# A change to a kernel

A Trainium2 kernel in Tile. Each change is traced through the code before it is run; then its result is given, and at the end why.

## The inputs

From the reference program:

~~~python
kernel_name = 'mk_flamingo_gated_d1_seqx_r2_7afba2'
~~~

The reference program's inputs, by name, type and shape:

~~~text
x: float32 [8, 512, 1024]
ctx_2048: float32 [8, 512, 1024]
mask_Bx1x2048_fk1: float32 [8, 1, 1024]
g_xattn: float32 [1]
g_ffn: float32 [1]
L0_xattn_Wq: float32 [512, 512]
L0_xattn_bq: float32 [512]
L0_xattn_Wk: float32 [512, 512]
L0_xattn_bk: float32 [512]
L0_xattn_Wv: float32 [512, 512]
L0_xattn_bv: float32 [512]
L0_ffn_input2: float32 [1024, 1024]
L0_ffn_scale: float32 []
L0_ffn_scale1: float32 []
~~~

## The kernel

This version passes the check below. Parts that the changes do not touch are left out, as marked.

~~~python
from contextlib import ExitStack
import concourse.bass as bass
import concourse.tile as tile
from concourse import mybir
from concourse.masks import make_identity
from concourse._compat import with_exitstack
F32 = mybir.dt.float32
FR = mybir.dt.float32r
BF = mybir.dt.bfloat16
I32 = mybir.dt.int32
AF = mybir.ActivationFunctionType
ALU = mybir.AluOpType
AX = mybir.AxisListType
PSUM = bass.MemoryType.PSUM
DRAM = bass.MemoryType.DRAM
NB, C, T, H, D = 8, 512, 1024, 16, 32
NG = 4
HG = 4
EPS = 1e-5
BIG = 1000.0
KS = 101
KM = 103
# ... lines 23 to 28 stand in the diff
        -39, -38, -36, -34, -33, -31, -29, -27, -24, -22,
    ),
    "f": (-19, -14, -13),
# ... lines 32 to 37 stand in the diff
def late_heads(b):
    return [i for i in range(HG) if early_tiles(b, i) < 4]
@with_exitstack
def tile_gated_xattn_ffn(
    ctx: ExitStack,
    tc: tile.TileContext,
    x: bass.AP,
    src: bass.AP,
    mask: bass.AP,
# ... lines 47 to 58 left out
):
    nc = tc.nc
    isq = 1.0 / (D ** 0.5)
    ET = mybir.EngineType
    ctx.enter_context(tc.manual_schedule(engines={ET.PE, ET.Activation, ET.DVE, ET.Pool}))
    const = ctx.enter_context(tc.tile_pool(name="const", bufs=1))
    dram = ctx.enter_context(tc.tile_pool(name="dram", bufs=1, space=DRAM))
    qhd = [dram.tile([C, T], F32, name=f"qh{b}") for b in range(NB)]
    qld = [dram.tile([C, T], F32, name=f"ql{b}") for b in range(NB)]
# ... lines 68 to 75 stand in the diff
    ident = const.tile([128, 128], F32, name="ident")
    make_identity(nc, ident)
    identb = const.tile([128, 128], BF, name="identb")
    nc.vector.tensor_copy(identb, ident)
    ones = const.tile([128, D], F32, name="ones")
# ... lines 81 to 112 stand in the diff
        nc.sync.dma_start(out=kt[0:32, 0:n, :], in_=hs)
# ... lines 114 to 120 stand in the diff
        ls = qld[b][h0 * D:(h0 + n) * D, t0:t0 + tn].rearrange("(h d) t -> d h t", d=D)
        nc.sync.dma_start(out=qt[0:32, 0:n, :], in_=ls)
        nc.sync.dma_start(out=qt[32:64, 0:n, :], in_=hs)
# ... lines 124 to 130 stand in the diff
            t.bitcast(I32), y.bitcast(I32), 0x7F800000, None, ALU.bitwise_and
        )
        nc.vector.tensor_scalar(t, t, QSUB, RND, ALU.max, ALU.mult)
# ... lines 134 to 144 stand in the diff
        junk = actx.enter_context(tc.tile_pool(name="junk", bufs=1))
        vst = actx.enter_context(tc.tile_pool(name="vst", bufs=2))
        mep = actx.enter_context(tc.tile_pool(name="mep", bufs=1))
        sm = actx.enter_context(tc.tile_pool(name="sma", bufs=2))
        pp = actx.enter_context(tc.tile_pool(name="pp", bufs=3, space=PSUM))
        pq = actx.enter_context(tc.tile_pool(name="pq", bufs=2, space=PSUM))
        xc = {}
        tmb = {}
        xst = {}
        wt = {}
        bcol = {}
        def tm_load(b):
# ... lines 157 to 181 stand in the diff
            xst[b, c, h] = xr
        def px1(b, c, h):
            if h == 0:
                xst[b, c] = [sm.tile([128, 2, 6], F32, name="bst")]
            nc.vector.bn_stats(xst[b, c][0][:, h, :], xst[b, c, h])
        def px2(b, c):
            st = xst[b, c][0]
            mv = sm.tile([128, 2], F32, name="bmv")
            nc.vector.bn_aggr(mv, st.rearrange("p a b -> p (a b)"))
# ... lines 191 to 195 left out
            g.tensor_tensor(u, r, r, ALU.mult)
            g.tensor_tensor(u, u, ve, ALU.mult)
            g.tensor_scalar(u, u, -0.5, 1.5, ALU.mult, ALU.add)
            g.tensor_tensor(r, r, u, ALU.mult)
            g.tensor_tensor(nb, r, mv[:, 0:1], ALU.mult)
            g.tensor_scalar(nb, nb, -1.0, 0.0, ALU.mult, ALU.add)
            xst[b, c] += [r, nb]
        def px3(b, c, h):
            xs = xst[b, c, h]
# ... lines 205 to 211 stand in the diff
            t = xc["x", b, c, h]
            nc.gpsimd.tensor_tensor(
                t[:, 1, :], xst[b, c, h], t[:, 0, :].bitcast(F32), ALU.subtract
            )
        cst = {}
        def pc1(b, c, h):
            cr = craw.tile([128, 512], F32, name="cr")
# ... lines 219 to 225 stand in the diff
            t = xc["c", b, c, h]
# ... lines 227 to 237 stand in the diff
            for d, i in ((0, 0), (2, 1), (4, 1), (7, 2), (8, 2)):
                nc.vector.tensor_copy(mr[:, d, :], f[:, i, :])
            for d, s, i in ((1, 0, 0), (3, 2, 1), (9, 7, 2)):
                nc.vector.tensor_tensor(
                    mr[:, d, :], f[:, i, :], mr[:, s, :].bitcast(F32), ALU.subtract
                )
            nc.vector.memset(f[:, 0, :], BIG)
            nc.vector.memset(f[:, 1, :], 1.0)
# ... lines 246 to 267 stand in the diff
        def chain_mm(ch, ps, n0, n1):
            kind, b, o, h = ch
            for n in range(n0, n1):
                wi, xi = PASSES[n // 4]
                c = n % 4
                if kind == "v":
                    lhsT = xc["c", b, c, h][:, xi, bass.ts(o, 128)]
                    rhs = wt["v"][wi][:, c, :]
                else:
                    lhsT = wt[kind][wi][:, c, bass.ts(o, 128)]
                    rhs = xc["x" if kind == "q" else "c", b, c, h][:, xi, :]
                nc.tensor.matmul(
                    out=ps, lhsT=lhsT, rhs=rhs, start=(n == 0), stop=(n == 11)
                )
        evs = {}
        def ev1(ch, ps):
            kind, b, o, h = ch
            if kind == "v":
                full = vst.tile([128, 512], F32, name="vfull")
                nc.vector.tensor_tensor(full, ps, bvb, ALU.add)
                evs[ch] = full
            else:
                full = stg.tile([128, 512], F32, name="full")
# ... lines 291 to 295 left out
        def ev2(ch):
            kind, b, o, h = ch
            if kind == "v":
                j = 4 * h + o
                full = evs.pop(ch)
# ... lines 301 to 303 left out
            hi = stg.tile([128, 512], FR, name="hi")
            nc.scalar.copy(hi, evs[ch][0])
            evs[ch].append(hi)
        def ev3(ch):
            kind, b, o, h = ch
            full, hi = evs.pop(ch)
            lo = stg.tile([128, 512], FR, name="lo")
            nc.gpsimd.tensor_tensor(lo, full, hi.bitcast(F32), ALU.subtract)
            dh, dl = (qhd, qld) if kind == "q" else (khd, kld)
            nc.sync.dma_start(
                out=dh[b][bass.ts(o, 128), bass.ts(h, 512)], in_=hi.bitcast(F32)
            )
            nc.sync.dma_start(
# ... lines 317 to 396 stand in the diff
            todo.setdefault(i, []).append((fn, a))
# ... lines 398 to 456 stand in the diff
                chains += [("k", b, o, h) for o in range(4)]
                chains += [("v", b, o, h) for o in range(4)]
# ... lines 459 to 473 stand in the diff
    vp = ctx.enter_context(tc.tile_pool(name="vp", bufs=9))
    pt = ctx.enter_context(tc.tile_pool(name="pt", bufs=10))
    ap_ = ctx.enter_context(tc.tile_pool(name="acc", bufs=2))
    ap2 = ctx.enter_context(tc.tile_pool(name="acc2", bufs=1))
    tp_ = ctx.enter_context(tc.tile_pool(name="tail", bufs=1))
# ... lines 479 to 484 stand in the diff
    units = [(b, g, hf) for b in range(NB) for g in range(NG) for hf in range(2)]
    NU = len(units)
    NS = 8 * NU
    ktile = {}
    qtile = {}
    vt = {}
    xt = {}
    sched = {}
    def at(p, fn):
        sched.setdefault(p, []).append(fn)
    def run(s, pos):
        for fn in sched.pop(5 * s + pos, ()):
            fn()
    def load_unit(u):
        b, g, hf = units[u]
        if hf == 0:
            kt = kp.tile([KM, HG, T], F32, name="kt")
            load_k(kt, b, g * HG, HG)
            ktile[b, g] = kt
# ... lines 504 to 509 stand in the diff
        xt[b, g] = t
    def load_v(b, j):
        t = vp.tile([128, C], F32, name="vt")
        nc.sync.dma_start(out=t, in_=vd[b][bass.ts(j, 128), :])
        vt[b, j] = t
    def pre_atoms(u):
        b, g, hf = units[u]
        late = late_heads(b)
        cols = [(i, t) for i in late for t in range(early_tiles(b, i), 4)]
        nr = len(cols)
        box = {}
        def one(n, i, tt, sh):
            if "mx" not in box:
                box["mx"] = smb.tile([128, nr, 2], F32, name="mx")
            ps = p_pre.tile([128, 512], F32, name="ps_pre")
            nc.tensor.matmul(
                out=ps,
                lhsT=qtile[u][0:KS, i, bass.ts(tt, 128)].bitcast(FR),
                rhs=ktile[b, g][0:KS, i, bass.ts(sh, 512)].bitcast(FR),
                start=True,
                stop=True,
            )
            nc.vector.tensor_reduce(box["mx"][:, n, sh:sh + 1], ps, AX.X, ALU.max)
        def fin0():
            nm = smb.tile([128, nr], F32, name="nm")
            nc.vector.tensor_reduce(nm, box["mx"], AX.X, ALU.max, negate=True)
            box["nm"] = nm
        def fin1():
            tp = p_pre.tile([128, 512], F32, name="ps_pre")
            nc.tensor.transpose(tp[0:nr, 0:128], box["nm"], ident)
            box["tp"] = tp
        def fin2():
            tp = box["tp"]
            mh = smb.tile([16, 2, 128], FR, name="mh")
            nc.vector.tensor_copy(mh[0:nr, 0, :], tp[0:nr, 0:128])
            nc.vector.tensor_tensor(
                mh[0:nr, 1, :], tp[0:nr, 0:128], mh[0:nr, 0, :].bitcast(F32), ALU.subtract
            )
            r = 0
            for i in late:
                n = 4 - early_tiles(b, i)
                nc.sync.dma_start(
                    out=msd[b][g * HG + i, :, 512 * (hf + 1) - 128 * n:512 * (hf + 1)].rearrange(
                        "z (a c) -> a z c", c=128
                    ),
# ... lines 555 to 571 stand in the diff
    accs = {}
    rcs = {}
    def av_out(u):
        t = op_.tile([128, 512], F32, name="av_sb")
        nc.scalar.copy(t, avs_[u])
        avs_[u] = t
    def sums0(u):
        b, g, hf = units[u]
        ps = p_pre.tile([128, 512], F32, name="ps_pre")
        for i in late_heads(b):
            c0 = 128 * early_tiles(b, i)
# ... lines 583 to 589 stand in the diff
        rcs[u] = ps
    def sums1(u):
        b, g, hf = units[u]
        t = op_.tile([128, 512], F32, name="sm_sb")
        late = late_heads(b)
        if len(late) == HG:
            nc.scalar.copy(t, rcs[u])
        else:
            c0 = 128 * early_tiles(b, 1)
            nc.scalar.copy(t[D:2 * D, c0:], rcs[u][D:2 * D, c0:])
            nc.scalar.copy(t[2 * D:, :], rcs[u][2 * D:, :])
        for i in late:
            c0 = 128 * early_tiles(b, i)
# ... lines 603 to 607 left out
        hs = bass.ts(hf, 512)
# ... lines 609 to 615 left out
        b, g, hf = units[u]
# ... lines 617 to 636 left out
        b, g, hf = units[u]
# ... lines 638 to 657 left out
        nm, ve, r, u = (w[:, i:i + 1] for i in range(2, 6))
# ... lines 659 to 670 left out
        nc.scalar.activation(y, xt[b, g], AF.Identity, bias=nb, scale=r)
# ... lines 672 to 687 left out
    def trq(b, g):
        q1 = tails[b, g]
        ps = p_pre.tile([128, T], BF, name="ps_pre")
# ... lines 691 to 697 left out
    def ffn(b, g, nh):
        q1T = tails[b, g][0]
        ps = p_pre.tile([128, 512], F32, name="ps_pre")
        for k in range(8):
            nc.tensor.matmul(
                out=ps,
                lhsT=q1T[:, k, :],
                rhs=q2[:, k, bass.ts(nh, 512)],
# ... lines 706 to 708 left out
        tails[b, g][1] = ps
    def fin(b, g, nh):
        o = op_.tile([128, 512], F32, name="o")
        nc.vector.scalar_tensor_tensor(
# ... lines 713 to 738 stand in the diff
            for p, f in zip(PB["f"], (f0, f1, f2)):
                at(c0 + p, f)
        if u + 2 < NU:
            at(c0, lambda u=u: load_unit(u + 2))
        if hf == 0:
            at(c0 + 90, lambda b=b, g=g: load_x(b, g))
# ... lines 745 to 749 left out
        if hf == 1:
# ... lines 751 to 754 left out
            ):
                at(c0 + PB[n], lambda f=f, p=p: f(*p))
            for z in range(3):
                at(c0 + PB["lq"][z], lambda z=z, p=p: ln2q(*p, z))
# ... lines 759 to 764 stand in the diff
        live = s < NS
        run(s, 0)
        new = None
# ... lines 768 to 774 stand in the diff
            if live:
                ps = p_qk.tile([128, 2, 512], F32, name="ps_qk")
                for i in range(2):
                    h = 2 * p + i
                    nc.tensor.matmul(
                        out=ps[:, i, :],
                        lhsT=ktile[b, g][0:KM, h, bass.ts(j, 128)].bitcast(FR),
                        rhs=qtile[u][0:KM, h, :].bitcast(FR),
# ... lines 783 to 785 left out
                P = pt.tile([128, 2, 512], F32, name="P")
                nc.scalar.activation(P, ps, AF.Exp)
                pts.append(P)
            run(s, 1 + p)
        def adds(j, pts, b, acc, first):
            for p in range(2):
                late = [i for i in (2 * p, 2 * p + 1) if early_tiles(b, i) < 4]
                if not late:
# ... lines 794 to 800 stand in the diff
                    first[p] = sl
                elif j == 1:
                    e = nc.vector if two else nc.gpsimd
# ... lines 804 to 811 stand in the diff
                    nc.gpsimd.tensor_tensor(dst, dst, sl, ALU.add)
        def av(j, pts, u, b, g):
            if j == 0:
                avs_[u] = p_av.tile([128, 512], F32, name="ps_av")
            for h in range(HG):
                nc.tensor.matmul(
                    out=avs_[u][bass.ts(h, D), :],
                    lhsT=vt[b, j][:, bass.ds((g * HG + h) * D, D)],
# ... lines 820 to 839 left out
def kernel(**inputs):
# ... lines 841 to 847 left out
    for name in _INS:
# ... lines 849 to 853 left out
        args.append(nc.dram_tensor(f"in_{name}_dram", a.shape, _mybir.dt.from_np(a.dtype), kind="ExternalInput").ap())
    for i, (shape, dtype) in enumerate(_OUTS):
        dt = _mybir.dt.from_np(_np.dtype(dtype))
        args.append(nc.dram_tensor(f"out_{i}_dram", shape, dt, kind="ExternalOutput").ap())
# ... lines 858 to 862 left out
~~~

## The check

Each version is built for the chip and then run in the instruction-level simulator with its race detector on. The run must end, and the outputs must be finite and agree with the reference within bounds. A version can fail by a data race, a semaphore race, a deadlock, NaN or inf, wrong values, a read of memory that it has not written, or a refusal by the build. The simulator fills memory that was never written with NaN and refuses most reads of bytes that still belong to an earlier tile. Tile gives a tile its slot at its first write; tiles of one tag take their slots in the order in which the code first writes them, while other ready work may be reordered; a deadlock over slots is found when the kernel is built.

## Change 1, to the kernel above

~~~diff
--- before.py
+++ after.py
@@ -23,6 +23,39 @@
 RND = 1.5 * 2.0 ** 20
 QSUB = 2.0 ** -6
 EARLY = (4, 2, 0, 0)
+P0 = {
+    "ld": (1, 8, 14, 10, 34, 64, 80, 58),
+    "wv": (1, 5, 9, 13),
+    "wq": (44, 50, 56, 62),
+    "ql": (24, 38, 52, 66, 80, 94, 108, 122),
+    "qa": (38, 52, 66, 80, 94, 108, 122, 136),
+    "qb": (44, 58, 72, 86, 100, 114, 128, 142),
+    "x1": (6, 12, 24, 30, 42, 48, 60, 66),
+    "x2": (14, 32, 50, 68),
+    "x3": (20, 26, 38, 44, 56, 62, 74, 80),
+    "x5": (24, 30, 42, 48, 60, 66, 78, 84),
+    "x6": (28, 34, 46, 52, 64, 70, 82, 88),
+    "xl": (0, 0, 4, 10, 22, 28, 40, 46),
+    "c3": (0, 0, 0, 0, 4, 16, 28, 40),
+    "c4": (0, 0, 0, 0, 8, 20, 32, 44),
+    "cl": (0, 0, 0, 0, 0, 4, 16, 28),
+}
+PA = {
+    "t": (2, 5),
+    "lag": 18,
+    "ex": 2,
+    "fin": (10, 12),
+    "ev": (2, 4, 6),
+    "x1": (-6, 0, 12, 18, 30, 36, 48, 54),
+    "x2": (2, 20, 38, 56),
+    "x3": (8, 14, 26, 32, 44, 50, 62, 68),
+    "x5": (12, 18, 30, 36, 48, 54, 66, 72),
+    "x6": (16, 22, 34, 40, 52, 58, 70, 76),
+    "xl": (-18, -12, 0, 6, 18, 24, 36, 42),
+    "c3": (-90, -78, -66, -54, -42, -30, -18, -6),
+    "c4": (-86, -74, -62, -50, -38, -26, -14, -2),
+    "cl": (-98, -86, -74, -62, -50, -38, -26, -14),
+}
 PB = {
     "atoms": (
         -59, -57, -54, -53, -51, -49, -48, -46, -44, -42,
@@ -32,6 +65,9 @@
     "av": 44, "s0": 58, "s1": 62, "s2": 79, "r0": 102, "r1": 107,
     "lm": 108, "ls": 112, "la": 113, "lb": 121, "lq": (127, 139, 144), "lc": 157,
     "tq": 168, "tc": 171, "ff": (188, 198), "fi": (191, 201),
+    "bg": (3, 16, 28),
+    "bx": 3,
+    "bj": (8, 12, 16, 20, 24),
 }
 def early_tiles(b, i):
     return EARLY[i]
@@ -68,8 +104,8 @@
     khd = [dram.tile([C, T], F32, name=f"kh{b}") for b in range(NB)]
     kld = [dram.tile([C, T], F32, name=f"kl{b}") for b in range(NB)]
     vd = [dram.tile([T, C], F32, name=f"v{b}") for b in range(NB)]
-    mqd = dram.tile([NB, 5, T], F32, name="mqd")
-    mkd = dram.tile([NB, 7, T], F32, name="mkd")
+    mqd = dram.tile([5, NB, T], F32, name="mqd")
+    mkd = dram.tile([7, NB, T], F32, name="mkd")
     msd = [dram.tile([H, 2, T], F32, name=f"ms{b}") for b in range(NB)]
     rsd = [dram.tile([H, T], F32, name=f"rs{b}") for b in range(NB)]
     rid = [dram.tile([H, T], F32, name=f"ri{b}") for b in range(NB)]
@@ -81,32 +117,28 @@
     nc.vector.memset(ones, 1.0)
     nhalf = const.tile([128, 1], F32, name="nhalf")
     nc.vector.memset(nhalf, -0.5)
-    def col(ap1, name):
-        t = const.tile([128, 1], F32, name=name)
-        nc.sync.dma_start(out=t, in_=ap1.partition_broadcast(128))
-        return t
-    tg = col(g_xattn, "tg")
-    tf = col(g_ffn, "tf")
-    sc = col(scale, "sc")
-    sc1 = col(scale1, "sc1")
-    nc.scalar.activation(tg, tg, AF.Tanh)
-    nc.scalar.activation(tf, tf, AF.Tanh)
-    rsc = const.tile([128, 1], F32, name="rsc")
-    nc.vector.reciprocal(rsc, sc)
-    nc.vector.tensor_tensor(tf, tf, rsc, ALU.mult)
-    rsc1 = const.tile([128, 1], F32, name="rsc1")
-    nc.vector.reciprocal(rsc1, sc1)
-    nc.vector.tensor_tensor(tf, tf, rsc1, ALU.mult)
     q2 = const.tile([128, T // 128, T], BF, name="q2")
     smc = const.tile([128, NB, T // 128], F32, name="smc")
-    nc.sync.dma_start(out=smc, in_=mask.rearrange("b o (j p) -> p (b o) j", p=128))
     tm64 = const.tile([64, NB * 2, 32], F32, name="tm64")
-    for i in range(HG):
-        nc.sync.dma_start(
-            out=tm64[bass.ts(i, 16)],
-            in_=mask.rearrange("b o (f a c) -> a (b o f) c", f=2, c=32),
-        )
-    nc.vector.tensor_scalar(tm64, tm64, tg[0:64], None, ALU.mult)
+    tg, tf, sc, sc1, rsc, rsc1 = (
+        const.tile([128, 1], F32, name=nm) for nm in ("tg", "tf", "sc", "sc1", "rsc", "rsc1")
+    )
+    def scal0():
+        for t, ap1 in ((tg, g_xattn), (tf, g_ffn), (sc, scale), (sc1, scale1)):
+            nc.sync.dma_start(out=t, in_=ap1.partition_broadcast(128))
+        for i in range(HG):
+            nc.sync.dma_start(
+                out=tm64[bass.ts(i, 16)],
+                in_=mask.rearrange("b o (f a c) -> a (b o f) c", f=2, c=32),
+            )
+    def scal1():
+        nc.scalar.activation(tg, tg, AF.Tanh)
+        nc.scalar.activation(tf, tf, AF.Tanh)
+        nc.vector.reciprocal(rsc, sc)
+        nc.vector.tensor_tensor(tf, tf, rsc, ALU.mult)
+        nc.vector.reciprocal(rsc1, sc1)
+        nc.vector.tensor_tensor(tf, tf, rsc1, ALU.mult)
+        nc.vector.tensor_scalar(tm64, tm64, tg[0:64], None, ALU.mult)
     def load_k(kt, b, h0, n):
         hs = khd[b][h0 * D:(h0 + n) * D, :].rearrange("(h d) t -> d h t", d=D)
         ls = kld[b][h0 * D:(h0 + n) * D, :].rearrange("(h d) t -> d h t", d=D)
@@ -114,7 +146,7 @@
         nc.sync.dma_start(out=kt[32:64, 0:n, :], in_=hs)
         nc.sync.dma_start(out=kt[64:96, 0:n, :], in_=ls)
         nc.sync.dma_start(
-            out=kt[96:103, 0:n, :], in_=mkd[b].unsqueeze(1).broadcast_to([7, n, T])
+            out=kt[96:103, 0:n, :], in_=mkd[:, b, :].unsqueeze(1).broadcast_to([7, n, T])
         )
     def load_q(qt, b, h0, n, t0, tn):
         hs = qhd[b][h0 * D:(h0 + n) * D, t0:t0 + tn].rearrange("(h d) t -> d h t", d=D)
@@ -124,7 +156,7 @@
         nc.sync.dma_start(out=qt[64:96, 0:n, :], in_=hs)
         nc.sync.dma_start(
             out=qt[96:101, 0:n, :],
-            in_=mqd[b][:, t0:t0 + tn].unsqueeze(1).broadcast_to([5, n, tn]),
+            in_=mqd[:, b, t0:t0 + tn].unsqueeze(1).broadcast_to([5, n, tn]),
         )
     def quant0(y, t):
         nc.vector.tensor_scalar(
@@ -134,11 +166,49 @@
         nc.gpsimd.tensor_tensor(y, y, t, ALU.add)
     def quant1(y, t, q):
         nc.vector.tensor_tensor(q, y, t, ALU.subtract)
+    def early_cols(b):
+        return [
+            (i, 4 * hf + t)
+            for i in range(HG) for hf in range(2) for t in range(early_tiles(b, i))
+        ]
+    def flip(tp, st, nr, sums):
+        for z in range(2 if sums else 1):
+            nc.tensor.transpose(tp[0:nr, bass.ts(z, 128)], st[:, z, 0:nr], ident)
+        return tp
+    def keep(b, g, cols, sums, tp, me):
+        nr = len(cols)
+        nc.vector.tensor_copy(me[0:nr, 0, :], tp[0:nr, 0:128])
+        nc.vector.tensor_tensor(
+            me[0:nr, 1, :], tp[0:nr, 0:128], me[0:nr, 0, :].bitcast(F32), ALU.subtract
+        )
+        me = me.bitcast(F32)
+        if sums:
+            nc.vector.tensor_copy(me[0:nr, 2, :], tp[0:nr, 128:256])
+        r = 0
+        while r < nr:
+            n = 1
+            while r + n < nr and cols[r + n] == (cols[r][0], cols[r][1] + n):
+                n += 1
+            i, tt = cols[r]
+            t = slice(128 * tt, 128 * (tt + n))
+            nc.sync.dma_start(
+                out=msd[b][g * HG + i, :, t].rearrange("z (a c) -> a z c", c=128),
+                in_=me[r:r + n, 0:2, :],
+            )
+            if sums:
+                nc.sync.dma_start(
+                    out=rsd[b][g * HG + i, t].rearrange("(a c) -> a c", c=128),
+                    in_=me[r:r + n, 2, :],
+                )
+            r += n
+    behind = [(NB - 2, g) for g in (2, 3)] + [(NB - 1, g) for g in range(NG)]
     with ExitStack() as actx:
-        wp = actx.enter_context(tc.tile_pool(name="w", bufs=1))
+        xc0 = actx.enter_context(tc.tile_pool(name="xc0", bufs=4))
+        xc1 = actx.enter_context(tc.tile_pool(name="xc1", bufs=4))
         xraw = actx.enter_context(tc.tile_pool(name="xraw", bufs=5))
         craw = actx.enter_context(tc.tile_pool(name="craw", bufs=2))
-        xcp = actx.enter_context(tc.tile_pool(name="xc", bufs=16))
+        xcx = actx.enter_context(tc.tile_pool(name="xcx", bufs=8))
+        wp = actx.enter_context(tc.tile_pool(name="w", bufs=1))
         stg = actx.enter_context(tc.tile_pool(name="stg", bufs=2))
         tmp_ = actx.enter_context(tc.tile_pool(name="tmb", bufs=2))
         ekp = actx.enter_context(tc.tile_pool(name="ek", bufs=2))
@@ -157,25 +227,29 @@
             t = tmp_.tile([128, T], F32, name="tmb")
             nc.sync.dma_start(out=t, in_=mask[b, 0].partition_broadcast(128))
             tmb[b] = t
-        def prep_w(nm, w, s):
-            hi = wp.tile([128, 4, C], FR, name=f"w{nm}h")
-            lo = wp.tile([128, 4, C], FR, name=f"w{nm}l")
-            for c in range(4):
-                raw = stg.tile([128, C], F32, name="full")
-                nc.sync.dma_start(out=raw, in_=w[bass.ts(c, 128), :])
-                if s is not None:
-                    nc.vector.tensor_scalar(raw, raw, s, None, ALU.mult)
-                nc.scalar.copy(hi[:, c, :], raw)
-                nc.vector.tensor_tensor(
-                    lo[:, c, :], raw, hi[:, c, :].bitcast(F32), ALU.subtract
-                )
-            wt[nm] = (hi, lo)
-        def prep_bias(nm, bb, s):
+        wraw = {}
+        def w_load(nm, w, tag):
+            wt[nm] = [wp.tile([128, 4, C], FR, name=f"w{nm}{z}") for z in "hl"]
+            raw = ekp.tile([128, 4, C], F32, name=tag)
+            wraw[nm] = raw
+            return [
+                lambda c=c: nc.sync.dma_start(out=raw[:, c, :], in_=w[bass.ts(c, 128), :])
+                for c in range(4)
+            ]
+        def w_conv(nm, c):
+            raw = wraw[nm][:, c, :]
+            hi, lo = (t[:, c, :] for t in wt[nm])
+            s = isq if nm == "q" else 1.0
+            nc.scalar.activation(hi, raw, AF.Copy, scale=s)
+            nc.vector.scalar_tensor_tensor(
+                lo, raw, s, hi.bitcast(F32), ALU.mult, ALU.subtract
+            )
+        def bias_load(nm, bb):
             t = wp.tile([128, 4], F32, name=f"b{nm}c")
             nc.sync.dma_start(out=t, in_=bb.rearrange("(o p) -> p o", p=128))
-            if s is not None:
-                nc.vector.tensor_scalar(t, t, s, None, ALU.mult)
             bcol[nm] = t
+        def bias_q():
+            nc.vector.tensor_scalar(bcol["q"], bcol["q"], isq, None, ALU.mult)
         def px_load(b, c, h):
             xr = xraw.tile([128, 512], F32, name="xr")
             nc.sync.dma_start(out=xr, in_=x[b, bass.ts(c, 128), bass.ts(h, 512)])
@@ -205,7 +279,7 @@
             _, r, nb = xst[b, c]
             nc.gpsimd.tensor_scalar(xs, xs, r, nb, ALU.mult, ALU.add)
         def px5(b, c, h):
-            t = xcp.tile([128, 2, 512], FR, name="xc")
+            t = xcx.tile([128, 2, 512], FR, name="xc")
             nc.scalar.copy(t[:, 0, :], xst[b, c, h])
             xc["x", b, c, h] = t
         def px6(b, c, h):
@@ -219,7 +293,7 @@
             nc.sync.dma_start(out=cr, in_=src[b, bass.ts(c, 128), bass.ts(h, 512)])
             cst[b, c, h] = cr
         def pc3(b, c, h):
-            t = xcp.tile([128, 2, 512], FR, name="xc")
+            t = (xc1 if h else xc0).tile([128, 2, 512], FR, name="xc")
             nc.scalar.copy(t[:, 0, :], cst[b, c, h])
             xc["c", b, c, h] = t
         def pc4(b, c, h):
@@ -227,11 +301,17 @@
             nc.gpsimd.tensor_tensor(
                 t[:, 1, :], cst[b, c, h], t[:, 0, :].bitcast(F32), ALU.subtract
             )
-        def mask_rows():
-            f = stg.tile([64, 4, 128], F32, name="full")
-            m8 = f[:, 3, :]
-            nc.sync.dma_start(out=m8, in_=mask.rearrange("b o (a c) -> (b o a) c", c=128))
-            mr = ekp.tile([64, 12, 128], FR, name="ekt")
+        mrow = {}
+        def mask0():
+            w = ekp.tile([8 * NB, 16, 128], F32, name="eqt")
+            nc.sync.dma_start(
+                out=w[:, 15, :], in_=mask.rearrange("b o (a c) -> (b o a) c", c=128)
+            )
+            mrow[0] = w
+        def mask1():
+            f = mrow[0][:, 12:15, :]
+            m8 = mrow[0][:, 15, :]
+            mr = mrow[0][:, 0:12, :].bitcast(FR)
             nc.vector.tensor_scalar(f[:, 0, :], m8, BIG, -BIG, ALU.mult, ALU.add)
             nc.vector.tensor_scalar(f[:, 1, :], m8, -BIG, None, ALU.mult)
             nc.vector.tensor_scalar(f[:, 2, :], m8, -BIG, BIG, ALU.mult, ALU.add)
@@ -246,22 +326,21 @@
             for d, i in ((5, 0), (6, 0), (10, 1), (11, 1)):
                 nc.vector.tensor_copy(mr[:, d, :], f[:, i, :])
             mr = mr.bitcast(F32)
-            for b in range(NB):
-                nc.sync.dma_start(
-                    out=mqd[b].rearrange("r (a c) -> a r c", c=128),
-                    in_=mr[bass.ts(b, 8), 0:5, :],
-                )
-                nc.sync.dma_start(
-                    out=mkd[b].rearrange("r (a c) -> a r c", c=128),
-                    in_=mr[bass.ts(b, 8), 5:12, :],
-                )
+            nc.sync.dma_start(
+                out=mqd.rearrange("r b (a c) -> (b a) r c", c=128), in_=mr[:, 0:5, :]
+            )
+            nc.sync.dma_start(
+                out=mkd.rearrange("r b (a c) -> (b a) r c", c=128), in_=mr[:, 5:12, :]
+            )
         q2s = {}
-        def q2a(k):
+        def q2l(k):
             w = ekp.tile([128, 2, T], F32, name="ekt")
             nc.sync.dma_start(out=w[:, 0, :], in_=in2[bass.ts(k, 128), :])
+            q2s[k] = w
+        def q2a(k):
+            w = q2s[k]
             nc.vector.tensor_scalar(w[:, 0, :], w[:, 0, :], sc1, None, ALU.mult)
             quant0(w[:, 0, :], w[:, 1, :])
-            q2s[k] = w
         def q2b(k):
             quant1(q2s[k][:, 0, :], q2s[k][:, 1, :], q2[:, k, :])
         PASSES = ((0, 0), (0, 1), (1, 0))
@@ -317,80 +396,44 @@
                 out=dl[b][bass.ts(o, 128), bass.ts(h, 512)], in_=lo.bitcast(F32)
             )
         exq = []
-        def early(b):
-            tiles = []
-            heads = [i for i in range(HG) if early_tiles(b, i) > 0]
-            cols = [
-                (i, 4 * hf + t)
-                for i in heads for hf in range(2) for t in range(early_tiles(b, i))
-            ]
+        def early(b, g, h0, cols, sums):
             nr = len(cols)
-            for g in range(NG):
-                if nr == 0:
-                    continue
-                box = {}
-                def load(g=g, box=box):
-                    kt = ekp.tile([KM, 2, T], F32, name="ekt")
-                    load_k(kt, b, g * HG, len(heads))
-                    qt = ekp.tile([KS, 2, T], F32, name="eqt")
-                    load_q(qt, b, g * HG, len(heads), 0, T)
-                    box["k"], box["q"] = kt, qt
-                    box["st"] = sm.tile([128, 2, nr], F32, name="est")
-                def tl(n, i, tt, box=box):
-                    kt, qt, st = box["k"], box["q"], box["st"]
-                    ps = pp.tile([128, T], F32, name="pp")
-                    for h in range(2):
-                        nc.tensor.matmul(
-                            out=ps[:, bass.ts(h, 512)],
-                            lhsT=qt[0:KS, i, bass.ts(tt, 128)].bitcast(FR),
-                            rhs=kt[0:KS, i, bass.ts(h, 512)].bitcast(FR),
-                            start=True,
-                            stop=True,
-                        )
-                    nm = st[:, 0, n:n + 1]
-                    nc.vector.tensor_reduce(nm, ps, AX.X, ALU.max, negate=True)
-                    def ex():
-                        jk = junk.tile([128, T], BF, name="jk")
-                        nc.scalar.activation(
-                            jk, ps, AF.Exp, bias=nm, accum_out=st[:, 1, n:n + 1]
-                        )
-                    exq.append(ex)
-                def fin1(box=box):
-                    tp = pp.tile([128, T], F32, name="pp")
-                    for z in range(2):
-                        nc.tensor.transpose(
-                            tp[0:nr, bass.ts(z, 128)], box["st"][:, z, :], ident
-                        )
-                    box["tp"] = tp
-                def fin2(g=g, box=box):
-                    tp = box["tp"]
-                    me = mep.tile([16, 3, 128], FR, name="me")
-                    nc.vector.tensor_copy(me[0:nr, 0, :], tp[0:nr, 0:128])
-                    nc.vector.tensor_tensor(
-                        me[0:nr, 1, :], tp[0:nr, 0:128], me[0:nr, 0, :].bitcast(F32), ALU.subtract
+            nh = cols[-1][0] - h0 + 1
+            box = {}
+            def load():
+                kt = ekp.tile([KM, 2, T], F32, name="ekt")
+                load_k(kt, b, g * HG + h0, nh)
+                qt = ekp.tile([KS, 2, T], F32, name="eqt")
+                load_q(qt, b, g * HG + h0, nh, 0, T)
+                box["k"], box["q"] = kt, qt
+                box["st"] = sm.tile([128, 2, 16], F32, name="est")
+            def tl(n, i, tt):
+                kt, qt, st = box["k"], box["q"], box["st"]
+                ps = pp.tile([128, T], F32, name="pp")
+                for h in range(2):
+                    nc.tensor.matmul(
+                        out=ps[:, bass.ts(h, 512)],
+                        lhsT=qt[0:KS, i - h0, bass.ts(tt, 128)].bitcast(FR),
+                        rhs=kt[0:KS, i - h0, bass.ts(h, 512)].bitcast(FR),
+                        start=True,
+                        stop=True,
                     )
-                    me = me.bitcast(F32)
-                    nc.vector.tensor_copy(me[0:nr, 2, :], tp[0:nr, 128:256])
-                    r = 0
-                    for i in heads:
-                        h = g * HG + i
-                        n = early_tiles(b, i)
-                        for hf in range(2):
-                            t = slice(512 * hf, 512 * hf + 128 * n)
-                            nc.sync.dma_start(
-                                out=msd[b][h, :, t].rearrange("z (a c) -> a z c", c=128),
-                                in_=me[r:r + n, 0:2, :],
-                            )
-                            nc.sync.dma_start(
-                                out=rsd[b][h, t].rearrange("(a c) -> a c", c=128),
-                                in_=me[r:r + n, 2, :],
-                            )
-                            r += n
-                k0 = len(tiles)
-                for n, (i, tt) in enumerate(cols):
-                    tiles.append([None, lambda n=n, i=i, tt=tt, tl=tl: tl(n, i, tt), None])
-                tiles[k0][0] = load
-                tiles[-1][2] = (fin1, fin2)
+                nm = st[:, 0, n:n + 1]
+                nc.vector.tensor_reduce(nm, ps, AX.X, ALU.max, negate=True)
+                def ex():
+                    jk = junk.tile([128, T], BF, name="jk")
+                    nc.scalar.activation(
+                        jk, ps, AF.Exp, bias=nm, accum_out=st[:, 1, n:n + 1]
+                    )
+                exq.append(ex if sums else None)
+            def fin1():
+                box["tp"] = flip(pp.tile([128, T], F32, name="pp"), box["st"], nr, sums)
+            def fin2():
+                me = mep.tile([16, 3, 128], FR, name="me")
+                keep(b, g, cols, sums, box["tp"], me)
+            tiles = [[None, lambda n=n, i=i, tt=tt: tl(n, i, tt), None] for n, (i, tt) in enumerate(cols)]
+            tiles[0][0] = load
+            tiles[-1][2] = (fin1, fin2)
             return tiles
         todo = {}
         def at(i, fn, *a):
@@ -398,59 +441,101 @@
         def run(i):
             for fn, a in todo.pop(i, ()):
                 fn(*a)
+        wl = w_load("k", wkT, "ekt")
+        c0raw = ekp.tile([128, 4, 512], F32, name="eqt")
+        for c in range(4):
+            wl[c]()
+            nc.sync.dma_start(out=c0raw[:, c, :], in_=src[0, bass.ts(c, 128), 0:512])
         tm_load(0)
+        bias_load("k", bk)
+        for f in w_load("v", wvT, "ekt"):
+            f()
+        bvb = wp.tile([128, C], F32, name="bvb")
         for c in range(4):
-            pc1(0, c, 0)
-        prep_w("k", wkT, None)
-        prep_bias("k", bk, None)
+            w_conv("k", c)
+            t = xc0.tile([128, 2, 512], FR, name="xc")
+            nc.scalar.copy(t[:, 0, :], c0raw[:, c, :])
+            nc.vector.tensor_tensor(
+                t[:, 1, :], c0raw[:, c, :], t[:, 0, :].bitcast(F32), ALU.subtract
+            )
+            xc["c", 0, c, 0] = t
+        def bvb_load():
+            nc.sync.dma_start(out=bvb, in_=bv.partition_broadcast(128))
+        def wq_load():
+            for f in w_load("q", wqT, "eqt"):
+                f()
+            bias_load("q", bq)
+        def smc_load():
+            nc.sync.dma_start(out=smc, in_=mask.rearrange("b o (j p) -> p (b o) j", p=128))
+        at(P0["ld"][0], bvb_load)
+        at(P0["ld"][1], smc_load)
+        at(P0["ld"][2], wq_load)
+        at(P0["ld"][3], scal0)
+        at(P0["ld"][4], scal1)
+        at(P0["ld"][5], mask0)
+        at(P0["ld"][6], mask1)
+        at(P0["ld"][7], bias_q)
         for c in range(4):
-            pc3(0, c, 0)
-            pc4(0, c, 0)
-        prep_w("v", wvT, None)
-        bvb = wp.tile([128, C], F32, name="bvb")
-        nc.sync.dma_start(out=bvb, in_=bv.partition_broadcast(128))
-        prep_w("q", wqT, isq)
-        prep_bias("q", bq, isq)
-        NSUB = 72
-        LAG = 9
-        def plan_x(b, z):
+            at(P0["wv"][c], w_conv, "v", c)
+            at(P0["wq"][c], w_conv, "q", c)
+        for k in range(8):
+            at(P0["ql"][k], q2l, k)
+            at(P0["qa"][k], q2a, k)
+            at(P0["qb"][k], q2b, k)
+        NSUB = 144
+        def plan_x(b, z, P):
+            n = 0
             for c in range(4):
-                y = z + 9 * c
                 for h in range(2):
-                    at(max(0, y - 6 + 3 * h), px_load, b, c, h)
-                    for d, f in ((0, px1), (7, px3), (9, px5), (11, px6)):
-                        at(y + d + 3 * h, f, b, c, h)
-                at(y + 4, px2, b, c)
-        def plan_c(b, h, z, w=6):
-            for c in range(4):
-                for d, f in ((0, pc1), (6, pc3), (8, pc4)):
-                    at(z + w * c + d, f, b, c, h)
-        plan_c(0, 1, 0, 4)
-        plan_x(0, 3)
+                    at(z + P["xl"][n], px_load, b, c, h)
+                    for nm, f in (("x1", px1), ("x3", px3), ("x5", px5), ("x6", px6)):
+                        at(z + P[nm][n], f, b, c, h)
+                    n += 1
+                at(z + P["x2"][c], px2, b, c)
+        def plan_c(b, z, hs, P):
+            for h in hs:
+                for c in range(4):
+                    n = 4 * h + c
+                    at(z + P["cl"][n], pc1, b, c, h)
+                    at(z + P["c3"][n], pc3, b, c, h)
+                    at(z + P["c4"][n], pc4, b, c, h)
+        ends = [0, 0]
+        plan_c(0, 0, (1,), P0)
+        plan_x(0, 0, P0)
         for b in range(NB):
             z = b * NSUB
             if b + 1 < NB:
-                at(z + 12, tm_load, b + 1)
-                plan_c(b + 1, 0, z + 21)
-                plan_c(b + 1, 1, z + 45)
-                plan_x(b + 1, z + NSUB - 3)
-            if b == 0:
-                at(1, mask_rows)
-                for k in range(8):
-                    at(12 + 6 * k, q2a, k)
-                    at(18 + 6 * k, q2b, k)
-            tiles = early(b)
+                at(z + 24, tm_load, b + 1)
+                plan_c(b + 1, z + NSUB, (0, 1), PA)
+                plan_x(b + 1, z + NSUB, PA)
+            if b == NB - 1:
+                continue
+            tiles = []
+            if b == NB - 2:
+                late = [
+                    (i, t) for i in late_heads(0) for t in range(8)
+                    if t % 4 >= early_tiles(0, i)
+                ]
+                tiles += early(0, 0, 1, [c for c in late if c[0] == 1], False)
+                tiles += early(0, 0, 2, [c for c in late if c[0] > 1], False)
+            for g in range(NG):
+                if (b, g) not in behind:
+                    tiles += early(b, g, 0, early_cols(b), True)
             for n, (load, fn, fins) in enumerate(tiles):
-                sub = z + NSUB + LAG + 3 * (n // 2) + 1 + n % 2
+                q = z + NSUB + PA["lag"] + 6 * (n // 2) + PA["t"][n % 2]
                 if load is not None:
-                    at(max(sub - 18, z + NSUB + 4), load)
-                def go(fn=fn, fins=fins, sub=sub):
+                    at(max(q - 36, z + NSUB + 8, ends[-2] + 1), load)
+                def go(fn=fn, fins=fins, q=q):
                     fn()
-                    at(sub + 1, exq.pop())
+                    ex = exq.pop()
+                    if ex is not None:
+                        at(q + PA["ex"], ex)
                     if fins is not None:
-                        at(sub + 5, fins[0])
-                        at(sub + 6, fins[1])
-                at(sub, go)
+                        at(q + PA["fin"][0], fins[0])
+                        at(q + PA["fin"][1], fins[1])
+                at(q, go)
+                if fins is not None:
+                    ends.append(q)
         for b in range(NB):
             chains = []
             for h in range(2):
@@ -459,15 +544,16 @@
             chains += [("q", b, o, h) for h in range(2) for o in range(4)]
             for i, ch in enumerate(chains):
                 ps = pq.tile([128, 512], F32, name="pq")
-                for k in range(3):
-                    sub = b * NSUB + 3 * i + k
-                    chain_mm(ch, ps, 4 * k, 4 * k + 4)
-                    run(sub)
-                at(sub + 1, ev1, ch, ps)
-                at(sub + 2, ev2, ch)
+                for k in range(6):
+                    q = b * NSUB + 6 * i + k
+                    chain_mm(ch, ps, 2 * k, 2 * k + 2)
+                    run(q)
+                q = b * NSUB + 6 * i + 5
+                at(q + PA["ev"][0], ev1, ch, ps)
+                at(q + PA["ev"][1], ev2, ch)
                 if ch[0] != "v":
-                    at(sub + 3, ev3, ch)
-        for i in range(NB * NSUB, (NB + 1) * NSUB + LAG + 12):
+                    at(q + PA["ev"][2], ev3, ch)
+        for i in range(NB * NSUB, (NB + 1) * NSUB + 72):
             run(i)
     kp = ctx.enter_context(tc.tile_pool(name="kst", bufs=2))
     qp_ = ctx.enter_context(tc.tile_pool(name="qst", bufs=3))
@@ -479,6 +565,8 @@
     xp = ctx.enter_context(tc.tile_pool(name="xp", bufs=2))
     op_ = ctx.enter_context(tc.tile_pool(name="ob", bufs=2))
     smb = ctx.enter_context(tc.tile_pool(name="smb", bufs=3))
+    bgp = ctx.enter_context(tc.tile_pool(name="bg", bufs=2))
+    bg1 = ctx.enter_context(tc.tile_pool(name="bg1", bufs=1))
     p_pre = ctx.enter_context(tc.tile_pool(name="p_pre", bufs=3, space=PSUM))
     p_qk = ctx.enter_context(tc.tile_pool(name="p_qk", bufs=2, space=PSUM))
     p_av = ctx.enter_context(tc.tile_pool(name="p_av", bufs=1, space=PSUM))
@@ -504,6 +592,14 @@
         qt = qp_.tile([KM, HG, 512], F32, name="qt")
         load_q(qt, b, g * HG, HG, hf * 512, 512)
         qtile[u] = qt
+    def load_max(u):
+        b, g, hf = units[u]
+        nc.sync.dma_start(
+            out=qtile[u][101:103, :, :],
+            in_=msd[b][g * HG:(g + 1) * HG, :, bass.ts(hf, 512)].rearrange(
+                "h r t -> r h t"
+            ),
+        )
     def load_x(b, g):
         t = xp.tile([128, T], F32, name="xt")
         nc.sync.dma_start(out=t, in_=x[b, bass.ts(g, 128), :])
@@ -555,17 +651,83 @@
                     in_=mh[r:r + n].bitcast(F32),
                 )
                 r += n
-            nc.sync.dma_start(
-                out=qtile[u][101:103, :, :],
-                in_=msd[b][g * HG:(g + 1) * HG, :, bass.ts(hf, 512)].rearrange(
-                    "h r t -> r h t"
-                ),
-            )
+            load_max(u)
         atoms = [
             lambda n=n, i=i, tt=tt, sh=sh: one(n, i, tt, sh)
             for n, (i, tt) in enumerate(cols) for sh in range(2)
         ]
         return atoms, fin0, fin1, fin2
+    def plan_behind():
+        n = 0
+        for b, g in behind:
+            cols = early_cols(b)
+            nr = len(cols)
+            box = {}
+            def load(b=b, g=g, i=0, box=box):
+                kt = bgp.tile([KM, 1, T], F32, name="bk")
+                load_k(kt, b, g * HG + i, 1)
+                qt = bgp.tile([KS, 1, T], F32, name="bq")
+                load_q(qt, b, g * HG + i, 1, 0, T)
+                box[i] = (kt, qt)
+                if i == 0:
+                    box["st"] = bg1.tile([128, 2, nr, 2], F32, name="bst")
+            def one(m, i, tt, sh, box=box):
+                kt, qt = box[i]
+                ps = p_pre.tile([128, 512], F32, name="ps_pre")
+                nc.tensor.matmul(
+                    out=ps,
+                    lhsT=qt[0:KS, 0, bass.ts(tt, 128)].bitcast(FR),
+                    rhs=kt[0:KS, 0, bass.ts(sh, 512)].bitcast(FR),
+                    start=True,
+                    stop=True,
+                )
+                nc.vector.tensor_reduce(
+                    box["st"][:, 0, m, sh:sh + 1], ps, AX.X, ALU.max, negate=True
+                )
+                box[m, sh] = ps
+            def ex(m, sh, box=box):
+                st = box["st"]
+                ps = box.pop((m, sh))
+                nc.scalar.activation(
+                    ps, ps, AF.Exp, bias=st[:, 0, m, sh:sh + 1],
+                    accum_out=st[:, 1, m, sh:sh + 1],
+                )
+            def join0(box=box):
+                st = box["st"]
+                cm = bg1.tile([128, 4, nr], F32, name="bcm")
+                nc.vector.tensor_tensor(cm[:, 0, :], st[:, 0, :, 0], st[:, 0, :, 1], ALU.min)
+                for sh in range(2):
+                    nc.vector.tensor_tensor(
+                        cm[:, 2 + sh, :], cm[:, 0, :], st[:, 0, :, sh], ALU.subtract
+                    )
+                box["cm"] = cm
+            def join1(box=box):
+                cm = box["cm"]
+                nc.scalar.activation(cm[:, 2:4, :], cm[:, 2:4, :], AF.Exp)
+            def join2(box=box):
+                cm, st = box["cm"], box["st"]
+                for sh in range(2):
+                    nc.vector.tensor_tensor(
+                        cm[:, 2 + sh, :], cm[:, 2 + sh, :], st[:, 1, :, sh], ALU.mult
+                    )
+                nc.vector.tensor_tensor(cm[:, 1, :], cm[:, 2, :], cm[:, 3, :], ALU.add)
+            def join3(box=box):
+                box["tp"] = flip(
+                    p_pre.tile([128, 512], F32, name="ps_pre"), box["cm"], nr, True
+                )
+            def join4(b=b, g=g, box=box):
+                me = bg1.tile([16, 3, 128], FR, name="bme")
+                keep(b, g, cols, True, box["tp"], me)
+            for i in sorted({c[0] for c in cols}):
+                at(40 * (n // 3), lambda load=load, i=i: load(i=i))
+                for m, (h, tt) in enumerate(cols):
+                    for sh in range(2) if h == i else ():
+                        p = 40 * (1 + n // 3) + PB["bg"][n % 3]
+                        at(p, lambda one=one, m=m, i=i, tt=tt, sh=sh: one(m, i, tt, sh))
+                        at(p + PB["bx"], lambda ex=ex, m=m, sh=sh: ex(m, sh))
+                        n += 1
+            for p, f in zip(PB["bj"], (join0, join1, join2, join3, join4)):
+                at(40 * (1 + n // 3) + p, f)
     tails = {}
     bst = {}
     avs_ = {}
@@ -583,7 +745,7 @@
             nc.tensor.matmul(
                 out=ps[bass.ts(i, D), c0:],
                 lhsT=ones,
-                rhs=accs[u][0][:, i, c0:],
+                rhs=accs[u][0][:, i - 1, c0:],
                 start=True,
                 stop=True,
             )
@@ -713,26 +875,13 @@
             o, tails[b, g][1], tf, xt[b, g][:, bass.ts(nh, 512)], ALU.mult, ALU.add
         )
         nc.sync.dma_start(out=out[b, bass.ts(g, 128), bass.ts(nh, 512)], in_=o)
-    load_unit(0)
-    load_unit(1)
-    load_x(0, 0)
-    for j in range(8):
-        load_v(0, j)
     for u in range(NU):
         b, g, hf = units[u]
         c0 = 40 * u
         atoms, f0, f1, f2 = pre_atoms(u)
-        if u == 0:
-            for a in atoms:
-                a()
-            f0()
-            f1()
-            f2()
-        elif u == 1:
-            for n, a in enumerate(atoms):
-                at(5 * (n // 4) + 1 + n % 4, a)
-            for n, f in enumerate((f0, f1, f2)):
-                at(c0 - 14 + 3 * n, f)
+        if u < 2:
+            load_unit(u)
+            load_max(u)
         else:
             for p, a in zip(PB["atoms"], atoms):
                 at(c0 + p, a)
@@ -759,6 +908,10 @@
             for nh in range(2):
                 at(c0 + PB["ff"][nh], lambda nh=nh, p=p: ffn(*p, nh))
                 at(c0 + PB["fi"][nh], lambda nh=nh, p=p: fin(*p, nh))
+    for j in range(8):
+        load_v(0, j)
+    load_x(0, 0)
+    plan_behind()
     pend = None
     for s in range(NS + 40):
         u, j = divmod(s, 8)
@@ -768,7 +921,7 @@
         if live:
             b, g, hf = units[u]
             if j == 0:
-                accs[u] = [ap_.tile([128, HG, 512], F32, name="acc"), None]
+                accs[u] = [ap_.tile([128, HG - 1, 512], F32, name="acc"), None]
                 first = {}
             pts = []
         for p in range(2):
@@ -794,7 +947,7 @@
                     continue
                 lo, hi = late[0], 2 * p + 2
                 c0 = 128 * max(early_tiles(b, i) for i in late)
-                dst = acc[0][:, lo:hi, c0:]
+                dst = acc[0][:, lo - 1:hi - 1, c0:]
                 sl = pts[p][:, lo - 2 * p:hi - 2 * p, c0:]
                 two = p == 1
                 if j == 0 or (two and j == 4):
@@ -804,8 +957,8 @@
                     e.tensor_tensor(dst, first[p], sl, ALU.add)
                 elif two and j == 5:
                     if acc[1] is None:
-                        acc[1] = ap2.tile([128, HG, 512], F32, name="acc2")
-                    d2 = acc[1][:, lo:hi, c0:]
+                        acc[1] = ap2.tile([128, 2, 512], F32, name="acc2")
+                    d2 = acc[1][:, lo - 2:hi - 2, c0:]
                     nc.vector.tensor_tensor(d2, first[p], sl, ALU.add)
                     nc.gpsimd.tensor_tensor(dst, dst, d2, ALU.add)
                 else:
~~~

### Trace

1. Hunks in order.
 - Tables: P0 and PA are new; PB gains bg, bx, bj.
 - DRAM: mqd and mkd become [5,NB,T] and [7,NB,T].
 - Constants: column loads move into scal0 and scal1. load_k and load_q take the new mask slices.
 - early_cols, flip, keep and `behind` are new.
 - Pools: xc splits into xc0 (4), xc1 (4) and xcx (8).
 - Weights: w_load and w_conv stage through tags ekt and eqt. mask_rows becomes mask0 and mask1. q2l is split from q2a.
 - early is reworked, with NSUB=144 and six substeps per chain.
 - Second phase: pools bgp (2) and bg1 (1) are new, as are load_max and plan_behind (tags bk, bq, bst, bcm, bme, more ps_pre).
 - acc shrinks to 3 heads and acc2 to 2. The preamble for u<2 is replaced.

2. Mask layout. `mqd.rearrange("r b (a c) -> (b a) r c", c=128)`: the stride of b is 1024 = 8·128, so (b a) merges into 64 rows, matching the `(b o a)` rows of `w[:, 15, :]`. Rows 0-4 go to mqd and 5-11 to mkd. In mask1 all twelve mr rows are written: 0,2,4,7,8, then 1,3,9, then 5,6,10,11. Reads use `mkd[:, b, :]`, shape [7,T]. Values and shapes agree.

3. Tag ekt (2 slots, 8 KiB each): wk raw, wv raw, q2l(0) at 24, q2l(1) at 38. wk raw is finished before the loop; wv raw ends at 13. q2l(2) at 52 follows q2b(0) at 44, and q2l(7) at 122 follows q2b(5) at 114. Tag eqt: c0raw, wq raw at 14 (last read 62), mask0 at 64, then the early load at 152. Each slot is released earlier in program order.

4. Is anything moved read before it is written? sc1 is loaded at 10 and read by q2a at 38. bvb is loaded at 1, smc at 8, and the first V evacuation is at 29+2. The bq column is loaded at 14 and scaled at 58, with Q chains from 96. wt["v"] is complete at 13, V chains from 24; wt["q"] is complete at 62. scal1 at 34 follows scal0 at 10. Writers all come first.

5. Input tiles. The h=0 chains end at z+47 and the next batch's xc0 write is at z+54. The h=1 chains end at z+95 and xc1 is rewritten from z+102. Q chains end at z+143 and xcx is rewritten from z+156. In xraw, P0 load 5 is at 28, where px6 number 0 also stands; it was appended first (n=0 before n=5). Load 7 and px6 number 2 share 46, again with px6 first. craw: load 2 at -74 follows pc4 number 0 at -86. No reversal.

6. early. DRAM stores of batch b are issued by z+149 and loads start at z+152. Slots: `ends[-2]+1` places each load after the last tl two groups back. Tag est is first written at tl; for g0 of the next batch that is 164, against the fin1 two groups back at 135. For b=6, group A has 4 columns, ending at 29, and group B has 16, loaded at 18 after the previous batch's last tl at 17. nr=16 fits est and me. PSUM: three 2-bank pp tiles plus two pq tiles make 8 banks. This phase closes.

7. Units 0 and 1 need maxima for late heads 1-3 of (0,0). A covers head 1, tiles 2,3,6,7; B covers heads 2 and 3, all 8 tiles; the b=0 early pass covers the rest. load_max then reads fully written msd rows.

8. Shrunken accumulators. p=0 gives lo=1, hi=2, index 0:1. p=1 gives lo=2, hi=4, index 1:3 in acc and 0:2 in acc2. sums0 reads i-1 for i=1..3, the same positions.

9. Space. The second phase gains 16 KiB (bk, bq, two each) plus about 2 KiB for bg1, and loses 4 KiB (acc) and 4 KiB (acc2). The tail-pool tiles are in omitted lines, so no total can be formed.

10. plan_behind operands. `nc.scalar.activation(ps, ps, AF.Exp, ...)` reads and writes fp32 PSUM on ScalarE; the Trainium skill's PSUM page allows ScalarE to read PSUM and to write it with 4-byte dtypes. Joining uses negated maxima: min, differences, Exp, multiply, add. The arithmetic is consistent.

11. plan_behind slots. cols has 8+4=12 entries, two halves each, so n grows by 24 per (b,g). Atoms stand at `40 * (1 + n // 3) + PB["bg"][n % 3]`. For the first (6,2): n=0 at 43, n=1 at 56, a middle one n=12 at 203, the last n=23 at 348 with ex at 351. The heads' bk and bq rotate over two slots: (6,2) head 0 loads at 0, head 1 at 40·5=200, (6,3) head 0 at 320. Head 0's last atom, n=15, is at 243, before 320. These are in order.

12. The joins of (6,2) use n=24: 40·9+(8,12,16,20,24) = 368, 372, 376, 380, 384. The first atom of (6,3) also has n=24: 40·9+3 = 363, with ex at 366. Do the two groups share a one-slot tag? `box["st"] = bg1.tile([128, 2, nr, 2], F32, name="bst")` comes from `bg1`, `bufs=1`. The tile() call at 320 takes no slot. The first write does: `nc.vector.tensor_reduce(box["st"][:, 0, m, sh:sh + 1], ps, ...)` at 363.

13. When is the old bst released? join0 at 368 reads `st[:, 0, :, 0]`, and join2 at 376 reads `st[:, 1, :, sh]`. Both are VectorE instructions, written after the reduce at 363. So the reduce needs the slot, the slot needs join0 and join2, and they stand behind it on VectorE.

14. Could the scheduler move join0 forward? `tc.manual_schedule(engines={ET.PE, ET.Activation, ET.DVE, ET.Pool})` names DVE, so VectorE keeps the written order. `run(s, pos)` pops keys in ascending order, 363 before 368. No second slot exists, so nothing breaks the cycle.

15. Remaining places. bcm is written at 368 and released by join3's transpose at 380; the next is at 688. bme likewise has 320 between uses. Only bst overlaps, at each of the five group boundaries.

16. Weighing. The first phase, mask layout and accumulators hold. The unformed space sum is only a possible refusal. The bst cycle follows from printed numbers on every schedule with VectorE in program order. The forecast is a slot deadlock found at build, at the first atom of (6,3).

Verdict before the run: it deadlocks (chance of passing: 5 in 100).

### Result

The version deadlocked.

~~~text
DeadlockException: Deadlock detected!
Tile kt_10598 (needed by I-10599, InstDMACopy from kernel.py::145) is waiting for a slot of tag 'kt' (without tag= or offset=, a tile's tag is its name) of pool 'kst' (bufs=2); all of that tag's slots are held by kt_10018, kt_9458.
Tile xt_10670 (needed by I-10671, InstDMACopy from kernel.py::605) is waiting for a slot of tag 'xt' (without tag= or offset=, a tile's tag is its name) of pool 'xp' (bufs=2); all of that tag's slots are held by xt_10103, xt_9530.
Tile vt_12056 (needed by I-12057, InstDMACopy from kernel.py::609) is waiting for a slot of tag 'vt' (without tag= or offset=, a tile's tag is its name) of pool 'vp' (bufs=9); all of that tag's slots are held by vt_10016, vt_10074, vt_12030, vt_9788, vt_9814, vt_9846, vt_9882, vt_9932, vt_9975.
Tile bst_10038 (needed by I-10321, InstTensorReduce from kernel.py::684) is waiting for a slot of tag 'bst' (without tag= or offset=, a tile's tag is its name) of pool 'bg1' (bufs=1); all of that tag's slots are held by bst_8006.
Tile ps_pre_10341 (needed by I-10342, InstMatmult from kernel.py::621) is waiting for a slot of tag 'ps_pre' (without tag= or offset=, a tile's tag is its name) of pool 'p_pre' (bufs=3); all of that tag's slots are held by ps_pre_10319, ps_pre_10324, ps_pre_10332.
Tile qt_10603 (needed by I-10604, InstDMACopy from kernel.py::154) is waiting for a slot of tag 'qt' (without tag= or offset=, a tile's tag is its name) of pool 'qst' (bufs=3); all of that tag's slots are held by qt_10023, qt_10291, qt_9718.
Tile bk_12270 (needed by I-12271, InstDMACopy from kernel.py::145) is waiting for a slot of tag 'bk' (without tag= or offset=, a tile's tag is its name) of pool 'bg' (bufs=2); all of that tag's slots are held by bk_10028, bk_11409.
Tile bq_12275 (needed by I-12276, InstDMACopy from kernel.py::154) is waiting for a slot of tag 'bq' (without tag= or offset=, a tile's tag is its name) of pool 'bg' (bufs=2); all of that tag's slots are held by bq_10033, bq_11414.
[cut]
~~~

## Trying a fix

Steps 12 to 14 found this fault: bst_10038, needed by the reduce I-10321, waits for the one slot of pool 'bg1' that bst_8006 holds. The first reduce of the next group needs a second slot, which `bgp` with its two bufs supplies.

~~~diff
--- before.py
+++ after.py
@@ -671,5 +671,5 @@
                 box[i] = (kt, qt)
                 if i == 0:
-                    box["st"] = bg1.tile([128, 2, nr, 2], F32, name="bst")
+                    box["st"] = bgp.tile([128, 2, nr, 2], F32, name="bst")
             def one(m, i, tt, sh, box=box):
                 kt, qt = box[i]
~~~

With two slots the reduce at 363 no longer waits for join0 at 368 and join2 at 376. A third bst comes at 683, long after join2, and bcm and bme never overlap. The new tag adds 192 bytes of data per partition before padding. The remaining risk is a second fault among the three ps_pre slots, whose other users partly stand in omitted lines, or values that the deadlock kept from being compared. Chance of passing: 85 in 100.

The patched version passed the check.

The pass confirms that a second `bst` slot removes the deadlock and that no second fault that the check can see lay behind it; nothing ran on a chip. The patch cures the fault for the check, adds no order and gives up no overlap. "The new tag adds 192 bytes" is true only net: two slots take 384 and `bg1` loses 192. Values in `PB["bj"]` that put `join2` after 351 and before 363 might also serve; untried.

## Why change 1 failed

The deciding rule is that a tile takes its slot at its first write, and that write waits for the last use of the slot's earlier tile. Under `manual_schedule` VectorE keeps the order of the code, so a reader written later cannot go first. Before the change no group of `plan_behind` existed: the early work of all batches ran in the first phase, where its statistics tile `est` came from `sm` with two slots.

On a chip. The build stops while the instructions are being ordered, so no program exists and nothing reaches a chip.

The trace in hindsight. The right cause was reached. Steps 12 to 14 decided it and hold: the new reduce, the two old readers, one slot, and one engine in written order. The run of the patched version bears them out, since a second slot alone let the build finish.

Step 14 took from the argument of `manual_schedule` that VectorE keeps the written order, and the message agrees. Step 9 left the space sum open because tail tiles are not printed; the patched version keeps both new pools and builds, so space is settled there. It touches neither the first phase nor the mask layout nor the smaller accumulators, and its outputs agree with the reference, as steps 2 and 8 led one to expect.

To carry over. When work on successive groups is placed at computed positions under a fixed engine order, compare the first write of each tile of a one-slot tag with the last use of the tile whose slot it must take, the tag's previous one. If the write comes first on the engine that must do that last use, the build deadlocks; it also does so where the last use waits for the write through work on other engines.
